# A change to a kernel

A Trainium2 kernel in Tile for eight cores. Each change is traced through the code before it is run; then its result is given, and at the end why.

## The inputs

From the reference program:

~~~python
kernel_name = 'mk_flamingo_gated_d1_seqx_r8_df9345'
~~~

The reference program's inputs, by name, type and shape, before any split over the cores:

~~~text
x: bfloat16 [8, 256, 128]
ctx_1024: bfloat16 [8, 256, 128]
g_xattn: bfloat16 [1]
g_ffn: bfloat16 [1]
L0_xattn_Wq: bfloat16 [128, 128]
L0_xattn_bq: bfloat16 [128]
L0_xattn_Wk: bfloat16 [128, 128]
L0_xattn_bk: bfloat16 [128]
L0_xattn_Wv: bfloat16 [128, 128]
L0_xattn_bv: bfloat16 [128]
L0_xattn_Er: bfloat16 [256, 8]
L0_ffn_gate_w: bfloat16 [15, 128]
L0_ffn_fc1_w: bfloat16 [15, 256, 128]
L0_ffn_fc1_b: bfloat16 [15, 256]
L0_ffn_geglu_mult: bfloat16 [15, 128]
L0_ffn_fc2_w: bfloat16 [15, 128, 128]
L0_ffn_fc2_b: bfloat16 [15, 128]
L0_ffn_s_fc1_w: bfloat16 [512, 128]
L0_ffn_s_fc1_b: bfloat16 [512]
L0_ffn_s_geglu_mult: bfloat16 [256]
L0_ffn_s_fc2_w: bfloat16 [128, 256]
L0_ffn_s_fc2_b: bfloat16 [128]
~~~

## The kernel

This version passes the check below.

~~~python
import concourse.bass as bass
from concourse import bass_isa, mybir
BF = mybir.dt.bfloat16
F32 = mybir.dt.float32
I32 = mybir.dt.int32
U32 = mybir.dt.uint32
ACT = mybir.ActivationFunctionType
ALU = mybir.AluOpType
AX = mybir.AxisListType
C0 = 4
IPW = 140
BIG = -3.0e38
SCALE = 8.0 ** -0.5
ALL8 = ("core_a", "core_b", "hbm")
def input_shard_spec():
    return {
        "x": (ALL8, None, None),
        "ctx_1024": (ALL8, None, None),
        "L0_ffn_s_fc1_w": (ALL8, None),
        "L0_ffn_s_fc1_b": (ALL8,),
        "L0_ffn_fc2_w": (None, ALL8, None),
        "L0_ffn_s_fc2_w": (ALL8, None),
    }
def kernel(tc, ins, outs):
    nc = tc.nc
    ET = mybir.EngineType
    with (
        tc.sbuf_pool(name="sb", bufs=1) as sb,
        tc.sbuf_pool(name="wk", bufs=3) as wk,
        tc.psum_pool(name="ps", bufs=2) as ps,
        tc.manual_schedule(engines={ET.PE, ET.Activation, ET.DVE, ET.Pool, ET.SP}),
    ):
        _body(nc, tc, ins, outs[0], sb, wk, ps)
def _body(nc, tc, ins, out, sb, wk, ps):
    def T(shape, name, dt=BF):
        return sb.tile(shape, dt, name=name)
    def mtile(shape, dt, name):
        return ps.tile(shape, dt, name=name, tag="m")
    x_sb = T([128, 2, 128], "x_sb")
    ctx_sb = T([128, 2, 128], "ctx_sb")
    ipad = T([128, IPW], "ipad")
    wqkv = T([128, 3, 128], "wqkv")
    wq2 = T([128, 128], "wq2")
    bk = T([128, 1], "bk")
    er = T([128, 2, 8], "er")
    m4 = T([128, 4], "m4")
    m16 = T([128, 16], "m16")
    mask1t = T([128, 16, 32], "mask1")
    ErS = T([128, 3, 384], "ErS")
    gx = T([128, 2], "gx")
    bv_bc = T([128, 128], "bv_bc")
    w1n = T([128, 4, 128], "w1n")
    wsn = T([64, 128], "wsn")
    w2n = T([120, 2, 128], "w2n")
    w2sn = T([16, 2, 128], "w2sn")
    slA = T([128, 64], "slA")
    slB = T([128, 784], "slB")
    GA = T([128, 8, 64], "GA")
    GB = T([128, 8, 784], "GB")
    mu = T([17, 128], "mu")
    gwn = T([16, 128], "gwn")
    fb = T([128, 5, 128], "fb")
    wz = T([128, 256], "wz")
    eps = T([128, 1], "eps", F32)
    xh = T([128, 2, 128], "xh")
    erz = T([128, 2, 544], "erz")
    xT = T([128, 264], "xT")
    V1 = T([128, 2, 16, 9], "V1")
    xh2 = T([128, 2, 128], "xh2")
    comb = T([128, 2, 5, 128], "comb")
    W1 = [T([128, 16, 32], f"W1_{i}") for i in range(8)]
    W2 = [T([128, 16, 11, 4], f"W2_{i}") for i in range(2)]
    PTa = T([128, 16, 256], "PTa")
    PTb = T([128, 16, 256], "PTb")
    qT = T([128, 256], "qT")
    kT = T([128, 256], "kT")
    cT = T([128, 256], "cT")
    wT = T([128, 3, 128], "wT")
    wqR = T([128, 16, 4, 8], "wqR")
    x1 = T([128, 2, 128], "x1", F32)
    xb = T([128, 2, 128], "xb", F32)
    def zero(eng, ap):
        eng.memset(ap.bitcast(U32), 0)
    zero(nc.gpsimd, ipad[:])
    nc.gpsimd.affine_select(out=ipad[:], in_=ipad[:], pattern=[[-1, IPW]], compare_op=ALU.not_equal, fill=1.0,
                            base=C0, channel_multiplier=1)
    zero(nc.gpsimd, fb[:].rearrange("p a b -> p (a b)"))
    nc.scalar.preload_act_table_set("natural_log_exp_and_others")
    nc.sync.dma_start(x_sb[:], ins["x"][0].rearrange("(p b) d -> p b d", b=2))
    nc.scalar.dma_start(er[:], ins["L0_xattn_Er"][:, :].rearrange("(b p) d -> p b d", p=128))
    nc.sync.dma_start(wqkv[:, 0, :], ins["L0_xattn_Wq"][:, :])
    with nc.allow_non_contiguous_dma(reason="bias columns"):
        nc.scalar.dma_start(wq2[:, 127:128], ins["L0_xattn_bq"][:].rearrange("(p o) -> p o", o=1))
    nc.sync.dma_start(ctx_sb[:], ins["ctx_1024"][0].rearrange("(p b) d -> p b d", b=2))
    nc.scalar.dma_start(wqkv[:, 1, :], ins["L0_xattn_Wk"][:, :])
    nc.sync.dma_start(wqkv[:, 2, :], ins["L0_xattn_Wv"][:, :])
    with nc.allow_non_contiguous_dma(reason="bias columns"):
        nc.sync.dma_start(bk[:], ins["L0_xattn_bk"][:].rearrange("(p o) -> p o", o=1))
    nc.sync.dma_start(wsn[:], ins["L0_ffn_s_fc1_w"][:, :])
    nc.sync.dma_start(w2n[:], ins["L0_ffn_fc2_w"][:, :, :].rearrange("e d f -> (e d) f").rearrange("(k p) f -> p k f", p=120))
    blk = (nc.sync.partition_id() * 15) // 4
    nc.sync.dma_start(w1n[:], ins["L0_ffn_fc1_w"][:, :, :].rearrange("e f d -> (e f) d")[bass.ds(blk * 128, 512), :]
                      .rearrange("(j p) d -> p j d", p=128))
    nc.sync.dma_start(slB[127:128, 0:512],
                      ins["L0_ffn_fc1_b"][:, :].rearrange("(o e) f -> o (e f)", o=1)[:, bass.ds(blk * 128, 512)])
    nc.sync.dma_start(w2sn[:], ins["L0_ffn_s_fc2_w"][:, :].rearrange("d (u f) -> d u f", u=2))
    nc.sync.dma_start(slA[127:128, :], ins["L0_ffn_s_fc1_b"][:].rearrange("(o f) -> o f", o=1))
    nc.sync.dma_start(mu[0:2, :], ins["L0_ffn_s_geglu_mult"][:].rearrange("(t p) -> t p", p=128))
    nc.sync.dma_start(mu[2:17, :], ins["L0_ffn_geglu_mult"][:, :])
    nc.sync.dma_start(gwn[0:15, :], ins["L0_ffn_gate_w"][:, :])
    nc.sync.dma_start(gx[:, 0:1], ins["g_xattn"][:].partition_broadcast(128))
    nc.sync.dma_start(gx[:, 1:2], ins["g_ffn"][:].partition_broadcast(128))
    for q in range(3):
        nc.sync.dma_start(fb[32 * q:32 * q + 1, :, :], ins["L0_ffn_fc2_b"][5 * q:5 * q + 5, :].rearrange("(o e) d -> o e d", o=1))
    nc.sync.dma_start(fb[96:97, 0, :], ins["L0_ffn_s_fc2_b"][:].rearrange("(o d) -> o d", o=1))
    nc.sync.dma_start(bv_bc[:], ins["L0_xattn_bv"][:].partition_broadcast(128))
    ident = ipad[:, C0:C0 + 128]
    mask1 = mask1t[:]
    zero(nc.vector, wz[:])
    zero(nc.vector, erz[:].rearrange("p a b -> p (a b)"))
    nc.vector.memset(eps[:], 1e-5)
    nc.vector.memset(xh[:, :, 127:128], 1.0)
    zero(nc.vector, xT[:, 256:264])
    with nc.allow_low_precision("sums of zeros and one 1"):
        nc.vector.tensor_reduce(m4[:], ident.rearrange("p (s i d) -> p i s d", s=4, i=4), AX.XY, ALU.add)
        nc.vector.tensor_reduce(m16[:], ident.rearrange("p (h d) -> p h d", d=8), AX.X, ALU.add)
    nc.vector.tensor_copy(mask1, m16[:].unsqueeze(2).to_broadcast([128, 16, 32]))
    zero(nc.gpsimd, ErS[:].rearrange("p a b -> p (a b)"))
    nc.gpsimd.affine_select(out=ErS[96:128, :, 256:384], in_=ErS[96:128, :, 256:384], pattern=[[0, 3], [-1, 128]],
                            compare_op=ALU.is_ge, fill=BIG, base=-1, channel_multiplier=1)
    for f in range(2):
        nc.gpsimd.tensor_copy(W2[f][96:128], ident[96:128, 96:100].unsqueeze(1).unsqueeze(1).to_broadcast([32, 16, 11, 4]))
    nc.gpsimd.memset(V1[:, :, :, 8:9], 1.0)
    zero(nc.gpsimd, PTb[:, :, 0:128])
    bk32 = T([128, 1], "bk32", F32)
    nc.gpsimd.tensor_copy(bk32[:], bk[:])
    nc.gpsimd.memset(xh2[:, :, 126:128], 1.0)
    zero(nc.gpsimd, comb[:].rearrange("p a b c -> p (a b c)"))
    nc.gpsimd.memset(comb[:, :, 0, 96:97], 1.0)
    def stile(shape, name, dt=F32):
        return ps.tile(shape, dt, name=name, tag="S", bufs=4)
    S0 = stile([128, 512], "S0")
    wp0 = stile([128, 256], "wp0")
    def spin(n):
        for _ in range(n):
            nc.tensor.matmul(wp0[:], wz[:, 0:128], wz[:], start=True, stop=True)
    spin(12)
    def stats(src):
        mv = wk.tile([128, 2, 2], F32, name="mv")
        st = wk.tile([128, 2, 6], F32, name="st")
        for b in range(2):
            nc.vector.bn_stats(st[:, b, :], src[:, b, :])
        for b in range(2):
            nc.vector.bn_aggr(mv[:, b, :], st[:, b, :])
        rs = wk.tile([128, 2], F32, name="rs")
        nc.scalar.activation(rs[:], mv[:, :, 1], ACT.Ln, bias=eps[:])
        nc.scalar.activation(rs[:], rs[:], ACT.Exp, scale=-0.5)
        return mv, rs
    def normed(src, dst, mv, rs, eng1=nc.vector):
        for b in range(2):
            (eng1 if b else nc.vector).tensor_scalar(
                dst[:, b, 0:127], src[:, b, 0:127], mv[:, b, 0:1], rs[:, b:b + 1], ALU.subtract, ALU.mult)
    mv1, rs1 = stats(x_sb)
    for b in range(2):
        nc.vector.tensor_copy(
            erz[:, b, :].rearrange("p (i c) -> p i c", c=136)[:, :, 0:128].rearrange(
                "p i (s e) -> p i s e", e=32)[:, :, 0:3, 0:8],
            er[:, b, :].unsqueeze(1).unsqueeze(1).to_broadcast([128, 4, 3, 8]))
    def e_mm(b):
        for i in range(4):
            nc.tensor.matmul(S0[:, 128 * b:128 * b + 132], erz[:, b, 128 * i:128 * i + 128],
                             ipad[:, C0 - i:C0 - i + 132], start=(b == 0 and i == 0), stop=(b == 1 and i == 3),
                             skip_group_check=True)
    e_mm(0)
    nc.vector.tensor_scalar(wq2[:, 0:127], wqkv[:, 0, 0:127], wqkv[:, 0, 127:128], None, ALU.subtract)
    tq = mtile([128, 128], BF, "tq")
    nc.tensor.transpose(tq[:], wq2[:], ident)
    e_mm(1)
    normed(x_sb, xh, mv1, rs1)
    nc.scalar.copy(wT[:, 0, :], tq[:])
    nc.scalar.copy(wqR[:], tq[:].rearrange("p (h d) -> p h d", d=8).unsqueeze(2).to_broadcast([128, 16, 4, 8]))
    t1 = mtile([128, 2, 128], BF, "t1")
    for b in range(2):
        nc.tensor.transpose(t1[:, b, :], xh[:, b, :], ident)
    nc.vector.tensor_copy(xT[:, 0:256].rearrange("d (p b) -> d b p", b=2), t1[:])
    tc_ = stile([128, 2, 128], "tc_", BF)
    for i in range(2):
        nc.tensor.transpose(tc_[:, i, :], ctx_sb[:, i, :], ident)
    tk = stile([128, 128], "tk", BF)
    nc.tensor.transpose(tk[:], wqkv[:, 1, :], ident)
    nc.vector.tensor_copy(cT[:].rearrange("d (p b) -> d b p", b=2), tc_[:])
    nc.scalar.copy(wT[:, 1, :], tk[:])
    spin(1)
    for s in range(3):
        nc.scalar.copy(ErS[32 * s:32 * s + 32, s, 0:260], S0[32 * s:32 * s + 32, 0:260])
    q_ps = mtile([128, 256], F32, "q_ps")
    nc.tensor.matmul(q_ps[:], wT[:, 0, :], xT[:, 0:256], start=True, stop=True)
    nc.vector.tensor_copy(qT[:], q_ps[:])
    def rp_mm(f, hb):
        xv = xT[:, 132 * f:132 * f + 132].rearrange("p (k s i) -> p k s i", s=3, i=4)
        rp = ps.tile([128, 8, 11, 4], F32, name="rp", tag="r")
        for h in range(8):
            for s in range(3):
                nc.tensor.matmul(rp[32 * s:32 * s + 32, h, :, :],
                                 wqR[:, 8 * hb + h, :, :].rearrange("p a b -> p (a b)"),
                                 xv[:, :, s, :], start=True, stop=True)
        return rp
    def build_w2(f, hb, rp):
        nc.vector.tensor_tensor(
            W2[f][0:96, 8 * hb:8 * hb + 8, :, :], rp[0:96],
            m4[0:96].unsqueeze(1).unsqueeze(1).to_broadcast([96, 8, 11, 4]), ALU.mult)
    def build_w1(ic, eng=nc.vector):
        eng.tensor_tensor(
            W1[ic][:], qT[:, 32 * ic:32 * ic + 32].unsqueeze(1).to_broadcast([128, 16, 32]), mask1, ALU.mult)
    build_w1(0)
    rp = rp_mm(0, 0)
    build_w2(0, 0, rp)
    k_ps = mtile([128, 256], F32, "k_ps")
    nc.tensor.matmul(k_ps[:], wT[:, 1, :], cT[:], start=True, stop=True)
    nc.scalar.activation(kT[:], k_ps[:], ACT.Identity, bias=bk32[:])
    build_w1(1)
    rp = rp_mm(0, 1)
    build_w2(0, 1, rp)
    tv = mtile([128, 128], BF, "tv")
    nc.tensor.transpose(tv[:], wqkv[:, 2, :], ident)
    nc.scalar.copy(wT[:, 2, :], tv[:])
    def qk(ic, jb):
        S = stile([128, 16, 32], "S")
        nc.tensor.matmul(S[:], kT[:, 128 * jb:128 * jb + 128], W1[ic][:], start=True, stop=False,
                         skip_group_check=True)
        return S
    def rel(S, ic, jb):
        for gi in range(8):
            g = 8 * ic + gi
            s, slot = g % 3, g // 3
            c0 = 255 - 4 * g + 128 * jb
            nc.tensor.matmul(S[:, :, 4 * gi:4 * gi + 4], ErS[:, s, c0:c0 + 128],
                             W2[slot // 11][:, :, slot % 11, :], start=False,
                             stop=(gi == 7), skip_group_check=True)
    def rel_exp(S, ic, jb):
        rel(S, ic, jb)
        pt = PTa if jb == 0 else PTb
        nc.scalar.activation(pt[:, :, 32 * ic:32 * ic + 32], S[:], ACT.Exp, scale=SCALE)
    def scores(ic, jb):
        rel_exp(qk(ic, jb), ic, jb)
    S00 = qk(0, 0)
    v_ps = mtile([128, 2, 128], F32, "v_ps")
    for b in range(2):
        nc.tensor.matmul(v_ps[:, b, :], cT[:, 128 * b:128 * b + 128], wT[:, 2, :], start=True, stop=True)
    nc.scalar.copy(V1[:, :, :, 0:8], v_ps[:].rearrange("p b (h d) -> p b h d", d=8))
    rp10 = rp_mm(1, 0)
    S10 = qk(1, 0)
    rel_exp(S00, 0, 0)
    rel_exp(S10, 1, 0)
    build_w1(2)
    build_w1(3)
    rp11 = rp_mm(1, 1)
    scores(2, 0)
    scores(3, 0)
    build_w2(1, 0, rp10)
    build_w2(1, 1, rp11)
    build_w1(4)
    build_w1(5, nc.gpsimd)
    build_w1(6, nc.gpsimd)
    build_w1(7, nc.gpsimd)
    gws = T([16, 128], "gws")
    nc.gpsimd.tensor_tensor(gws[0:15, :], gwn[0:15, :], gwn[0:15, 127:128].to_broadcast([15, 128]), ALU.subtract)
    w1s = T([128, 4, 128], "w1s")
    wss = T([64, 128], "wss")
    nc.vector.tensor_tensor(w1s[:], w1n[:], w1n[:, :, 127:128].to_broadcast([128, 4, 128]), ALU.subtract)
    nc.vector.tensor_tensor(wss[:], wsn[:], wsn[:, 127:128].to_broadcast([64, 128]), ALU.subtract)
    scores(4, 0)
    scores(5, 0)
    muT = T([128, 17], "muT")
    gT = T([128, 16], "gT")
    tm = mtile([128, 64], BF, "tm")
    tw = mtile([128, 864], BF, "tw")
    nc.tensor.transpose(tm[:, 0:17], mu[:], ident[0:17, 0:17])
    nc.tensor.transpose(tm[:, 32:47], gws[0:15, :], ident[0:15, 0:15])
    for j in range(4):
        nc.tensor.transpose(tw[:, 128 * j:128 * j + 128], w1s[:, j, :], ident)
    nc.tensor.transpose(tw[:, 784:848], wss[:], ident[0:64, 0:64])
    for u in range(2):
        nc.tensor.transpose(tw[:, 512 + 16 * u:528 + 16 * u], w2sn[:, u, :], ident[0:16, 0:16])
        nc.tensor.transpose(tw[:, 544 + 120 * u:664 + 120 * u], w2n[:, u, :], ident[0:120, 0:120])
    nc.vector.tensor_copy(muT[:], tm[:, 0:17])
    nc.vector.tensor_copy(gT[:, 0:15], tm[:, 32:47])
    nc.vector.tensor_copy(slA[0:127, :], tw[0:127, 784:848])
    nc.vector.tensor_copy(slB[0:127, 0:512], tw[0:127, 0:512])
    nc.vector.tensor_tensor(slB[:, 512:784].rearrange("p (u d) -> p u d", d=16),
                            tw[:, 512:784].rearrange("p (u d) -> p u d", d=16),
                            muT[:].unsqueeze(2).to_broadcast([128, 17, 16]), ALU.mult)
    with tc.collective(replica_groups=[list(range(8))], shared_outs=[GA[:], GB[:]], sems=1) as cc:
        (recv,) = cc.sems
        inc = cc.remote_dma_broadcast_einops(GA[:], slA[:], remote_sem=recv, repeat="R p f -> S p R f")
        inc += cc.remote_dma_broadcast_einops(GB[:], slB[:], remote_sem=recv, repeat="R p f -> S p R f")
        cc.wait_inc(recv, inc, acquire=[GA[:], GB[:]])
    scores(6, 0)
    scores(7, 0)
    tg = T([128, 2], "tg", F32)
    ta = T([128, 2], "ta", F32)
    tb = T([128, 2], "tb", F32)
    tsg = T([128, 2], "tsg", F32)
    nc.scalar.activation(ta[:], gx[:], ACT.Abs)
    nc.scalar.activation(tsg[:], gx[:], ACT.Sign)
    nc.scalar.activation(ta[:], ta[:], ACT.Exp, scale=-2.0)
    nc.vector.tensor_scalar(tb[:], ta[:], 1.0, None, ALU.add)
    nc.vector.reciprocal(tb[:], tb[:])
    nc.vector.tensor_scalar(ta[:], ta[:], -1.0, 1.0, ALU.mult, ALU.add)
    nc.vector.tensor_tensor(ta[:], ta[:], tb[:], ALU.mult)
    nc.vector.tensor_tensor(tg[:], ta[:], tsg[:], ALU.mult)
    nc.vector.scalar_tensor_tensor(
        xb[:], bv_bc[:].unsqueeze(1).to_broadcast([128, 2, 128]), tg[:, 0:1], x_sb[:], ALU.mult, ALU.add)
    scores(4, 1)
    scores(5, 1)
    scores(6, 1)
    scores(7, 1)
    def w1T(u, t):
        if u < 2:
            return GA[:].rearrange("p r f -> p (r f)")[:, 256 * t + 128 * u:256 * t + 128 * u + 128]
        k = 2 * (u - 2) + t
        r = max(r for r in range(8) if r * 15 // 4 <= k)
        j = k - r * 15 // 4
        return GB[:, r, 128 * j:128 * j + 128]
    def w2T(u):
        return GB[:, :, 512 + 16 * u:528 + 16 * u]
    def spin2(n):
        wp = ps.tile([128, 512], F32, name="wp", tag="r")
        for _ in range(n):
            nc.tensor.matmul(wp[:, 0:256], wz[:, 0:128], wz[:], start=True, stop=True)
    lib_t = T([128, 2], "lib_t")
    nc.gpsimd.partition_broadcast(lib_t[:], xh2[0:1, 0, 126:128])
    def weighted_values():
        O = mtile([128, 2, 16, 9], F32, "O")
        for b in range(2):
            for h in range(16):
                nc.tensor.matmul(O[:, b, h, :], PTa[:, h, :].rearrange("j (p b) -> j b p", b=2)[:, b, :],
                                 V1[:, 0, h, :], start=(b == 0 and h == 0), stop=False, skip_group_check=True)
        for b in range(2):
            for h in range(16):
                nc.tensor.matmul(O[:, b, h, :], PTb[:, h, :].rearrange("j (p b) -> j b p", b=2)[:, b, :],
                                 V1[:, 1, h, :], start=False, stop=True, skip_group_check=True)
        rec = wk.tile([128, 2, 16], F32, name="rec", bufs=1)
        nc.vector.reciprocal(rec[:], O[:, :, :, 8])
        at = wk.tile([128, 2, 16, 8], F32, name="at")
        nc.vector.scalar_tensor_tensor(
            at[:], O[:, :, :, 0:8], tg[:, 0:1],
            rec[:].unsqueeze(3).to_broadcast([128, 2, 16, 8]), ALU.mult, ALU.mult)
        nc.vector.tensor_tensor(x1[:], at[:].rearrange("p b h d -> p b (h d)"), xb[:], ALU.add)
        return rec
    x2T = T([128, 256], "x2T")
    combT = T([128, 5, 256], "combT")
    mine = T([128, 2, 128], "mine")
    Bsb = T([128, 15, 256], "Bsb")
    ok = T([128, 2, 16], "ok")
    nok = T([1, 1], "nok", I32)
    ones = T([128, 1], "ones")
    nc.vector.memset(ones[:], 1.0)
    def count_ok(rec):
        nc.vector.tensor_scalar(ok[:], rec[:], 2.0 ** -80, None, ALU.is_ge)
        nc.vector.scalar_tensor_tensor(ok[:], rec[:], 2.0 ** 80, ok[:], ALU.is_le, ALU.mult)
    def moe(rec=None):
        if rec is not None:
            spin2(20)
        mv, rs = stats(x1)
        normed(x1, xh2, mv, rs)
        t3 = mtile([128, 256], BF, "t3")
        for b in range(2):
            nc.tensor.transpose(t3[:, 128 * b:128 * b + 128], xh2[:, b, :], ident)
        nc.vector.tensor_copy(x2T[:], t3[:])
        groups = [(0, 1)] + [(2 + 2 * i, 3 + 2 * i) for i in range(7)] + [(16,)]
        X, G, GE, XC, A = {}, {}, {}, {}, {}
        def pe_xg(k):
            G[k] = stile([128, 2, 256], "G")
            X[k] = stile([128, 2, 256], "X")
            for t, dst in ((1, G[k]), (0, X[k])):
                for i, u in enumerate(groups[k]):
                    nc.tensor.matmul(dst[:, i, :], w1T(u, t), x2T[:], start=True, stop=True)
        def act_gelu(k):
            n = len(groups[k])
            GE[k] = wk.tile([128, 2, 256], BF, name="ge")
            nc.scalar.activation(GE[k][:, 0:n, :], G[k][:, 0:n, :], ACT.Gelu)
        def dve_t(k):
            n = len(groups[k])
            XC[k] = wk.tile([128, 2, 256], BF, name="xc", bufs=9)
            nc.vector.tensor_tensor(XC[k][:, 0:n, :], X[k][:, 0:n, :], GE[k][:, 0:n, :], ALU.mult)
            if k == 0:
                A[k] = XC[k]
        def mul_a(k, eng=nc.vector):
            n = len(groups[k])
            e = groups[k][0] - 2
            A[k] = wk.tile([128, 2, 256], BF, name="a", bufs=8)
            eng.tensor_tensor(A[k][:, 0:n, :], XC[k][:, 0:n, :], Bsb[:, e:e + n, :], ALU.mult)
        def pe_y(k):
            for i, u in enumerate(groups[k]):
                for b in range(2):
                    nc.tensor.matmul(y[:, b, :], A[k][:, i, 128 * b:128 * b + 128], w2T(u),
                                     start=(k == 0 and i == 0 and b == 0), stop=(k == 8), skip_group_check=True)
        spin2(2)
        lg = mtile([128, 2, 16], F32, "lg")
        for b in range(2):
            nc.tensor.matmul(lg[:, b, 0:15], x2T[:, 128 * b:128 * b + 128], gT[:, 0:15], start=True, stop=True)
        mx = wk.tile([128, 2, 8], F32, name="mx")
        nmx = wk.tile([128, 2], F32, name="nmx")
        ex = wk.tile([128, 2, 15], F32, name="ex")
        em = wk.tile([128, 2, 15], F32, name="em")
        sa = wk.tile([128, 2], F32, name="sa")
        st3 = wk.tile([128, 2], F32, name="st3")
        for b in range(2):
            nc.vector.max(mx[:, b, :], lg[:, b, 0:15])
        nc.vector.tensor_scalar(nmx[:], mx[:, :, 0], -1.0, None, ALU.mult)
        for b in range(2):
            nc.scalar.activation(ex[:, b, :], lg[:, b, 0:15], ACT.Exp, bias=nmx[:, b:b + 1],
                                 accum_out=sa[:, b:b + 1])
        nc.scalar.preload_act_table_set("gelu_and_others")
        if rec is not None:
            count_ok(rec)
        pe_xg(0)
        pe_xg(1)
        for b in range(2):
            nc.vector.scalar_tensor_tensor(em[:, b, :], lg[:, b, 0:15], mx[:, b, 2:3], ex[:, b, :],
                                           ALU.is_ge, ALU.mult, accum_out=st3[:, b:b + 1])
        nc.vector.scalar_tensor_tensor(st3[:], sa[:], 1e-20, st3[:], ALU.mult, ALU.add)
        nc.vector.reciprocal(st3[:], st3[:])
        nc.vector.tensor_tensor(
            comb[:, :, :, 0:96].rearrange("p b j (q c) -> p b q j c", c=32)[:, :, :, :, 0],
            em[:].rearrange("p b (q j) -> p b q j", j=5),
            st3[:].unsqueeze(2).unsqueeze(3).to_broadcast([128, 2, 3, 5]), ALU.mult)
        y = mtile([128, 2, 128], F32, "y")
        if rec is not None:
            nps = mtile([1, 32], F32, "nps")
            nc.tensor.matmul(nps[:], ones[:], ok[:].rearrange("p b h -> p (b h)"), start=True, stop=True)
            spin2(12)
        for j0, j1 in ((0, 3), (3, 5)):
            tcm = ps.tile([128, 3, 256], BF, name="tcm", tag="r")
            for j in range(j0, j1):
                for b in range(2):
                    nc.tensor.transpose(tcm[:, j - j0, 128 * b:128 * b + 128], comb[:, b, j, :], ident)
            nc.vector.tensor_copy(combT[:, j0:j1, :], tcm[:, 0:j1 - j0, :])
        for q in range(3):
            nc.gpsimd.partition_broadcast(Bsb[:, 5 * q:5 * q + 5, :], combT[32 * q:32 * q + 1, :, :])
        for k in range(9):
            act_gelu(k)
            dve_t(k)
            if k < 7:
                pe_xg(k + 2)
            if k == 2:
                pe_y(0)
            if k == 5:
                mul_a(1)
                if rec is not None:
                    with nc.allow_low_precision("a count"):
                        nc.vector.tensor_reduce(nok[:], nps[:], AX.X, ALU.add)
            if k == 6:
                mul_a(2)
                mul_a(3)
            if k == 7:
                mul_a(4)
                pe_y(1)
        for j in range(5):
            for b in range(2):
                nc.tensor.matmul(y[:, b, :], combT[:, j, 128 * b:128 * b + 128], fb[:, j, :], start=False,
                                 stop=False, skip_group_check=True)
        for k in (5, 6, 7, 8):
            mul_a(k)
        for k in (2, 3, 4, 5, 6, 7, 8):
            pe_y(k)
        good = nc.values_load(nok[0:1, 0:1], min_val=0, max_val=4096) if rec is not None else None
        nc.vector.scalar_tensor_tensor(mine[:], y[:], tg[:, 1:2], x1[:], ALU.mult, ALU.add)
        return good
    rec = weighted_values()
    good = moe(rec)
    with tc.If(good < 4096):
        nc.scalar.preload_act_table_set("natural_log_exp_and_others")
        Ssb = [T([128, 512], f"Ssb{i}", F32) for i in range(2)]
        Msb = [T([128, 512], f"Msb{i}", F32) for i in range(2)]
        for ic in range(8):
            n = 1 if ic < 4 else 2
            for jb in range(n):
                S = qk(ic, jb)
                rel(S, ic, jb)
                nc.vector.tensor_copy(Ssb[jb][:], S[:].rearrange("p h i -> p (h i)"))
                nc.gpsimd.partition_all_reduce(Msb[jb][:], Ssb[jb][:], 128, bass_isa.ReduceOp.max)
            if n == 2:
                nc.vector.tensor_tensor(Msb[0][:], Msb[0][:], Msb[1][:], ALU.max)
            for jb in range(n):
                nc.vector.tensor_tensor(Ssb[jb][:], Ssb[jb][:], Msb[0][:], ALU.subtract)
                nc.scalar.activation((PTa, PTb)[jb][:, :, 32 * ic:32 * ic + 32],
                                     Ssb[jb][:].rearrange("p (h i) -> p h i", i=32), ACT.Exp, scale=SCALE)
        weighted_values()
        moe()
    every = T([128, 8, 256], "every")
    with tc.collective(replica_groups=[list(range(8))], shared_outs=[every[:]], sems=2) as cc:
        incs = [cc.remote_dma_broadcast_einops(
            every[64 * i:64 * i + 64], mine[64 * i:64 * i + 64].rearrange("p b d -> p (b d)"), remote_sem=cc.sems[i],
            repeat="R p f -> S p R f") for i in range(2)]
        for i in range(2):
            cc.wait_inc(cc.sems[i], incs[i], acquire=[every[64 * i:64 * i + 64]])
            (nc.scalar if i else nc.sync).dma_start(
                out[:, :, :].rearrange("r (p b) d -> p r (b d)", b=2)[64 * i:64 * i + 64], every[64 * i:64 * i + 64])
~~~

## The check

Each version is built for the chip and then run in the instruction-level simulator with its race detector on. The run must end, and the outputs must be finite and agree with the reference within bounds. A version can fail by a data race, a semaphore race, a deadlock, NaN or inf, wrong values, a read of memory that it has not written, or a refusal by the build. The simulator fills memory that was never written with NaN and refuses most reads of bytes that still belong to an earlier tile. Tile gives a tile its slot at its first write; tiles of one tag take their slots in the order in which the code first writes them, while other ready work may be reordered; a deadlock over slots is found when the kernel is built.

## Change 1, to the kernel above

~~~diff
--- before.py
+++ after.py
@@ -240,7 +240,7 @@
     def rel_exp(S, ic, jb):
         rel(S, ic, jb)
         pt = PTa if jb == 0 else PTb
-        nc.scalar.activation(pt[:, :, 32 * ic:32 * ic + 32], S[:], ACT.Exp, scale=SCALE)
+        nc.scalar.activation(pt[:, :, 32 * ic:32 * ic + 32], S[:], ACT.Exp, scale=60 * SCALE)
     def scores(ic, jb):
         rel_exp(qk(ic, jb), ic, jb)
     S00 = qk(0, 0)
~~~

### Trace

1. The diff has one hunk. In `rel_exp`, the Exp activation's immediate goes from `SCALE` to `60 * SCALE`, or 0.3536 to 21.21. It affects what is written to `PTa[:, :, 32*ic:+32]` for jb = 0 and to `PTb` for jb = 1. No tile, tag, bank, semaphore, shape or index changes.

2. Legality and ordering. The scale is still an immediate, and ScalarE still reads one PSUM bank (`S`, 16 × 32 fp32 = 2 KiB) and writes bf16 SBUF. Tags `S`, `m` and `r` see the same sequence of first writes, so no new wait or slot cycle arises. Races, deadlock and build refusal close here.

3. Who runs `rel_exp`? `rel_exp(S00, 0, 0)`, `rel_exp(S10, 1, 0)`, then `scores(2..7, 0)` and `scores(4..7, 1)`: 12 blocks, all in the first pass. The block under `tc.If(good < 4096)` calls `qk` and `rel` directly and has its own `ACT.Exp, scale=SCALE`. So the second pass keeps the right scale.

4. Does the masked entry break? `ErS` holds BIG = -3.0e38. Times 21.21 this is about -6.4e39, beyond fp32, so the affine gives -inf. The Trainium skill's ScalarE page states that exp sends -Inf to 0. The masked probability stays 0, as before.

5. What does the first pass compute? `O[:, b, h, 8]` is the sum of exp(60·s) over the allowed keys, since V1's column 8 is 1.0. `rec` is its reciprocal. If every sum stayed within range, the attention would be a softmax sixty times too sharp, and finite but wrong values would go out unless the fallback ran.

6. When does the fallback run? `ok` is `rec >= 2.0 ** -80` times `rec <= 2.0 ** 80`. It has 128 × 2 × 16 = 4096 entries; the `ones` matmul sums partitions and `tensor_reduce` sums 32 columns into `nok`. `good < 4096` holds as soon as one entry fails. Since 2^80 = e^55.5, one scaled score s above about 0.92 in any of the 4096 rows suffices, as does a row whose allowed scores all lie well below -0.92 (the first row has a single key). Each core decides for its own batch. Ordinary scores of a few tenths' spread over 16 heads and 256 rows reach that somewhere. The input magnitudes are not printed, so this is likely rather than certain.

7. Does a non-finite sum defeat the test? Above s = 1.48 the exponent passes 88.7 and P is inf; the sum is inf, `rec` is 0, `is_ge` gives 0. A NaN compares false as well. The count then drops, so control still goes to the fallback. Inf in P against V of both signs gives NaN in O, `at`, `x1` and the first `moe`. Whether such an intermediate alone ends the run is not shown by the printed check, which demands finite outputs.

8. Does anything from the first pass survive the fallback? `PTa` is rewritten for ic 0..7; `PTb` columns 128..255 for ic 4..7, while columns 0..127 keep their zeros. `O` starts with `start=(b == 0 and h == 0)`, which clears the bank's bits, so old NaN bytes are overwritten by the next matmuls. `x1` is wholly rewritten from `at` and `xb`; `xb` and `tg` do not depend on P. `xh2` columns 0..126, `x2T`, `em`, the 15 used columns of `comb`, `combT`, `Bsb`, `y` and `mine` are all rewritten before use. `comb`'s other entries are never touched by NaN data. This closes on `weighted_values()` followed by `moe()`.

9. Fallback arithmetic. `Ssb - Msb[0]` is at most 0, and BIG minus a modest maximum stays finite; the Exp lies in [0, 1]. For ic = 0..3 only jb = 0 is used, matching the zeros in `PTb`; for ic = 4..7 the maximum of both blocks is taken. Every sum is at least 1. The second result is the true softmax.

10. Weighing. No ordering or memory fault exists. The riskiest point is the first-pass P: an inf or NaN on the way comes first among the risks, then wrong values if a core keeps all 4096 sums in range. Against the first stands `with tc.If(good < 4096)`, which recomputes with the unchanged scale. The forecast is a pass through the fallback, with considerable doubt about non-finite intermediates.

Verdict before the run: it passes the check (chance of passing: 52 in 100).

### Result

The version produced NaN or inf.

~~~text
concourse.bass_interp.WorkerFailure: Worker process crashed during simulation: 1 (exit code 1), 2 (exit code 1), 3 (exit code 1), 4 (exit code 1), 5 (exit code 1), 6 (exit code 1), 7 (exit code 1), 8 (exit code 1)
Worker 1 raised bass_rust.NonfiniteError: dt.float32@S_327_set:[[512, 128], [1, 512]]_scaled_and_biased has 57088 nonfinite elements, 87.109375%
(The other workers' errors are in this exception's `raised`, and on stderr.)
~~~

## Trying a fix

Worker 1's message gives 57088 nonfinite elements in a 128 by 512 scaled input named S_327_set. The masked keys of block (0, 0) are 127 - q for queries 0 to 31: 3568, times 16 heads, exactly 57088. There `rel` adds BIG, and `scale=60 * SCALE` turns -3.0e38 into about -6.4e39, hence -inf. Step 4 has this product but takes it for harmless. The simulator refuses it at the affine, before Exp or the fallback. A repair must keep the affine finite and also avoid Exp overflow, the risk of step 7, and a zero sum before `reciprocal`. Clamping S to ±3.5 in `rel_exp` does all three; a smaller BIG would cure only the mask. The fallback's Exp keeps `SCALE`, where BIG stays finite.

~~~diff
--- before.py
+++ after.py
@@ -241,4 +241,5 @@
         rel(S, ic, jb)
         pt = PTa if jb == 0 else PTb
+        nc.vector.tensor_scalar(S[:], S[:], -3.5, 3.5, ALU.max, ALU.min)
         nc.scalar.activation(pt[:, :, 32 * ic:32 * ic + 32], S[:], ACT.Exp, scale=60 * SCALE)
     def scores(ic, jb):
~~~

Exp now sees at most 74.25 in magnitude, so sums and reciprocals stay finite. Masked terms near 6e-33 vanish beside any sum that `ok` accepts, and a score clamped from above still fails `ok`. The VectorE step follows `rel` and precedes the Exp in code order, so no slot cycle arises. The remaining risk is a core whose 4096 sums all lie within 2^±80: it would skip the fallback and give wrong values. A pass is more likely. Chance of passing: 73 in 100.

The patched version passed the check.

The clamped first pass clears the check, and the patch cures the fault: scale 60 stays, and the affine is finite. It gives up the sharpening of S beyond ±3.5 and the exact 0 at masked keys. The run does not show that the clamp on unmasked scores was needed; the patched version was not run on a chip. Against the mask alone, a smaller magnitude in `BIG` is another place to mend.

## Why change 1 failed

The simulator judges the scaled and biased argument of an activation; that comes from the message, the overflow from the code. In the kernel before the change the factor `SCALE`, below 1, protected the mask: -3.0e38 became about -1.06e38, inside the fp32 limit of about 3.4e38.

On a chip only the checker objects, since by the Trainium skill's ScalarE page the masked probability would still be 0; this was not run.

The trace in hindsight. Step 4 went wrong. It computed the right number, "about -6.4e39, beyond fp32, so the affine gives -inf", and then closed it because exp of -Inf is 0. That settles the chip's result; that the simulator judges only what comes out of the function was assumed. The check lists "NaN or inf" as a failure without confining it to the outputs, and this -inf is certain at the first masked block whatever the inputs.

Step 7 left open whether a nonfinite intermediate alone ends the run, but asked it only of P and what follows from P, not of the -inf of step 4. Step 10 therefore put a possible inf in P, which depends on the input magnitudes, above the certain one. The fallback of steps 6 to 9 could not help, because the run stops in the first pass, before `good` is loaded. The thresholds 0.92 and 1.48 recount correctly but do not decide the case.

To carry over. When a change enlarges an activation's scale or the mask fill, multiply the two and compare with the fp32 limit: this simulator rejects a nonfinite scaled argument even where exp would turn it into 0.
